# A change to a kernel

A Trainium2 kernel in raw Bass. Each change is traced through the code before it is run; then its result is given, and at the end why.

## The inputs

From the reference program:

~~~python
kernel_name = 'mk_gnn_ffn_d2_gnn_r32_13c8d6'
~~~

The reference program's inputs, by name, type and shape:

~~~text
x: float32 [3125, 256]
src: int32 [53125]
dst: int32 [53125]
edge_attr_16: float32 [53125, 16]
L0_gnn_mW1: float32 [528, 512]
L0_gnn_mb1: float32 [512]
L0_gnn_mW2: float32 [512, 256]
L0_gnn_mb2: float32 [256]
L0_gnn_uW1: float32 [512, 512]
L0_gnn_ub1: float32 [512]
L0_gnn_uW2: float32 [512, 256]
L0_gnn_ub2: float32 [256]
L0_ffn_sW1: float32 [256, 256]
L0_ffn_sb1: float32 [256]
L0_ffn_sW2: float32 [256, 128]
L0_ffn_sb2: float32 [128]
L0_ffn_sW3: float32 [128, 256]
L0_ffn_sb3: float32 [256]
L0_ffn_eW1: float32 [4, 256, 128]
L0_ffn_eb1: float32 [4, 128]
L0_ffn_eW2: float32 [4, 128, 64]
L0_ffn_eb2: float32 [4, 64]
L0_ffn_eW3: float32 [4, 64, 256]
L0_ffn_eb3: float32 [4, 256]
L0_ffn_gW: float32 [256, 4]
L0_ffn_gb: float32 [4]
L1_gnn_W_l1: float32 [256, 256]
L1_gnn_b1: float32 [256]
L1_gnn_W_r1: float32 [256, 256]
L1_gnn_W_l2: float32 [256, 256]
L1_gnn_b2: float32 [256]
L1_gnn_W_r2: float32 [256, 256]
L1_ffn_attention_mask: float32 [8, 1, 1, 128]
L1_ffn_wr: float32 [256, 1]
L1_ffn_br: float32 [1]
L1_ffn_w1: float32 [256, 1024]
L1_ffn_b1: float32 [1024]
L1_ffn_w2: float32 [1024, 256]
L1_ffn_b2: float32 [256]
~~~

## The kernel

This version passes the check below. Parts that the changes do not touch are left out, as marked.

~~~python
from contextlib import ExitStack
import concourse.bass as bass
from concourse import mybir
ALU = mybir.AluOpType
ACT = mybir.ActivationFunctionType
AX = mybir.AxisListType
F32 = mybir.dt.float32
F32R = mybir.dt.float32r
F16 = mybir.dt.float16
BF16 = mybir.dt.bfloat16
I32 = mybir.dt.int32
U32 = mybir.dt.uint32
I16 = mybir.dt.int16
P = 128
N_NODES = 3125
D = 256
KD = D // P
HID = 512
KH = HID // P
N_EDGES = 53125
EDGE_DIM = 16
NT = -(-N_NODES // P)
NPAD = NT * P
EC = -(-N_EDGES // P)
EPAD = EC * P
GROUP = 2 * P
NG = (N_EDGES + NT * (GROUP - 1)) // GROUP
NSLOT = NG * GROUP
NCOL = 2 * NG
REC = 2 + 2 * EDGE_DIM
# ... lines 31 to 40 stand in the diff
    def __init__(self, nc, ctx, prefix=""):
        self.nc, self.ctx, self.prefix, self.sems = nc, ctx, prefix, []
    def sb(self, name, shape, dt=F32):
        return self.ctx.enter_context(self.nc.sbuf_tensor(self.prefix + name, shape, dt))
    def ps(self, name, shape, dt=F32):
        return self.ctx.enter_context(self.nc.psum_tensor(self.prefix + name, shape, dt))
    def sem(self, name):
        self.sems.append(self.nc.alloc_semaphore(self.prefix + name))
        return self.sems[-1]
    def clear_sems(self):
        for sem in self.sems:
            self.nc.sync.sem_clear(sem)
            self.nc.release_semaphore(sem)
class Chain:
    def __init__(self, eng, sem):
        self.eng, self.sem, self.n = eng, sem, 0
    def link(self, ins):
        ins.then_inc(self.sem, 1)
        self.n += 1
        self.eng.wait_ge(self.sem, self.n)
def chunks(eng):
    yield 0
    with eng.Fori(1, NCH) as c:
        yield c
def load_ahead(eng, load, store, after_first=None):
# ... lines 66 to 70 left out
    with eng.Fori(1, NCH - 1) as c:
        load(c + 1)
        store(c)
    store(NCH - 1)
def wait_past(eng, sem, count):
    if not (isinstance(count, int) and count == 0):
        eng.wait_ge(sem, count)
def layer_norm_chunk(dve, done, at, x, xn, stats, small):
    for t in range(CH):
        dve.bn_stats(stats[:, t, :], x[:, t, :]).then_inc(done, 1)
    dve.wait_ge(done, at + CH)
    mean, var, rstd, diff, diff2 = (small[:, n, :] for n in range(5))
    dve.tensor_tensor(mean, stats[:, :, 1], stats[:, :, 4], ALU.add).then_inc(done, 1)
    dve.tensor_tensor(diff, stats[:, :, 1], stats[:, :, 4], ALU.subtract).then_inc(done, 1)
    dve.tensor_tensor(var, stats[:, :, 2], stats[:, :, 5], ALU.add).then_inc(done, 1)
    dve.wait_ge(done, at + CH + 3)
    dve.tensor_scalar(mean, mean, 0.5, None, ALU.mult).then_inc(done, 1)
    dve.tensor_tensor(diff2, diff, diff, ALU.mult).then_inc(done, 1)
    dve.tensor_scalar(var, var, 1.0 / D, EPS, ALU.mult, ALU.add).then_inc(done, 1)
    dve.wait_ge(done, at + CH + 6)
    dve.scalar_tensor_tensor(out=var, in0=diff2, scalar=0.25, in1=var, op0=ALU.mult, op1=ALU.add).then_inc(done, 1)
    dve.wait_ge(done, at + CH + 7)
    bits = rstd.bitcast(I32)
    dve.tensor_scalar(bits, var.bitcast(I32), 1, None, ALU.logical_shift_right).then_inc(done, 1)
    dve.wait_ge(done, at + CH + 8)
    dve.tensor_scalar(bits, bits, -1.0, float(0x5F3759DF), ALU.mult, ALU.add).then_inc(done, 1)
    for n in range(NEWTON):
        first = at + CH + 9 + 4 * n
        dve.wait_ge(done, first)
        dve.tensor_tensor(diff, rstd, rstd, ALU.mult).then_inc(done, 1)
        dve.wait_ge(done, first + 1)
        dve.tensor_tensor(diff, diff, var, ALU.mult).then_inc(done, 1)
        dve.wait_ge(done, first + 2)
        dve.tensor_scalar(diff, diff, -0.5, 1.5, ALU.mult, ALU.add).then_inc(done, 1)
        dve.wait_ge(done, first + 3)
        dve.tensor_tensor(rstd, rstd, diff, ALU.mult).then_inc(done, 1)
    dve.wait_ge(done, at + CH + 9 + 4 * NEWTON)
    for t in range(CH):
        dve.tensor_scalar(xn[:, t, :], x[:, t, :], mean[:, t:t + 1], rstd[:, t:t + 1], ALU.subtract,
                          ALU.mult).then_inc(done, 1)
NEWTON = 4
LN_STEPS = 2 * CH + 9 + 4 * NEWTON
def stage_constants(nc, C):
    with ExitStack() as ctx:
        m = Mem(nc, ctx)
        s_iota, s_done = m.sem("s_iota"), m.sem("s_const")
        with nc.Block() as block:
            @block.gpsimd
            def _(pool):
                pool.iota(C.iota_i[:, :], [[1, P]], base=0, channel_multiplier=0).then_inc(s_iota, 1)
                pool.iota(C.iota_h[:, :], [[1, NCOL]], base=0, channel_multiplier=0,
                          allow_small_or_imprecise_dtypes=True).then_inc(s_iota, 1)
                pool.iota(C.part_i[:, :], [[0, 1]], base=0, channel_multiplier=1).then_inc(s_iota, 1)
            @block.vector
            def _(dve):
# ... lines 126 to 128 left out
                step.link(dve.tensor_copy(C.iota_b[:, :], C.iota_i[:, :]))
                step.link(dve.tensor_copy(C.part_f[:, :], C.part_i[:, :]))
                step.link(dve.tensor_scalar(C.ident[:, :], C.iota_f[:, :], C.part_f[:, 0:1], None, ALU.is_equal))
                step.link(dve.tensor_scalar(C.before[:, :], C.iota_f[:, :], C.part_f[:, 0:1], None, ALU.is_gt))
                step.link(dve.memset(C.ones[:, :], 1.0))
                step.link(dve.memset(C.zeros[:, :], 0.0))
                step.link(dve.memset(C.zeros_w[:, :], 0.0))
def stage_prepare(nc, C, A, S):
    with ExitStack() as ctx:
        m = Mem(nc, ctx)
        key = [m.sb(f"key{k}", [P, EC], I32) for k in range(2)]
# ... lines 140 to 154 stand in the diff
        off = m.sb("off", [P, NT])
        hit = m.sb("hit", [P, NT])
        gk_i = m.sb("gk_i", [P, 2], I32)
        gk = m.sb("gk", [P, 2])
        bkt_f = m.sb("bkt_f", [P, 2])
# ... lines 160 to 175 stand in the diff
        p_out = [m.sb(f"p_out{b}", [P, HID]) for b in range(2)]
        q_out = [m.sb(f"q_out{b}", [P, HID]) for b in range(2)]
        stats = m.sb("stats", [P, CH, 6])
        small = m.sb("small", [P, 5, CH])
# ... lines 180 to 204 stand in the diff
                for k, src in enumerate((A.src, A.dst)):
                    sp.dma_start(key[k][:, :], src.rearrange("(p c) -> p c", c=EC)).then_inc(s_key, 16)
                sp.dma_start(attr[:, :], A.edge_attr.rearrange("(p c) w -> p (c w)", c=EC)).then_inc(s_attr, 16)
                sp.wait_ge(s_fill, 3)
# ... lines 209 to 230 stand in the diff
                pool.memset(fill[:, :, 1:2].bitcast(U32), 0).then_inc(s_fill, 1)
# ... lines 232 to 257 stand in the diff
                act.dma_start(C.bucket[0:1, 0, :], S.bucket.rearrange("(a k) -> a k", a=1)).then_inc(s_bkt_in, 16)
                act.wait_ge(s_bkt, 2)
# ... lines 260 to 315 stand in the diff
                step = Chain(dve, s_dve)
# ... lines 317 to 349 stand in the diff
                    step.link(dve.tensor_copy(grp[:, :], grp_i[:, :]))
                    step.link(dve.tensor_tensor_scan(start[:, :], grp[:, :], grp[:, :], 0.0, ALU.add, ALU.bypass))
# ... lines 352 to 371 stand in the diff
                        step.link(dve.tensor_scalar(hit[:, :], start[:, :], gk[:, j:j + 1], None, ALU.is_le, ALU.add,
# ... lines 373 to 455 stand in the diff
        m = Mem(nc, ctx)
        GB, TB = 4, 8
        G, T = 2 * GB, 2 * TB
        NI = NG // G
        assert NI * G == NG
        p_hl = m.sb("p_hl", [P, NT, 2, HID], F32R)
        w_c, w_ch = m.sb("w_c", [P, HID]), m.sb("w_ch", [P, HID])
        w_cat = m.sb("w_cat", [P, HID], F32R)
        rb = [m.sb(f"rb{b}", [P, GB, 2 * REC]) for b in range(2)]
        wide = [m.sb(f"wide{b}", [P, 2, P]) for b in range(2)]
        hot = [m.sb(f"hot{b}", [P, 2, P]) for b in range(4)]
# ... lines 467 to 473 left out
        s_p, s_p_high, s_p_low = [m.sem(f"e_p{c}") for c in range(NCH)], m.sem("e_p_high"), m.sem("e_p_low")
        s_w, s_rec = m.sem("e_w"), [m.sem(f"e_rec{b}") for b in range(2)]
        s_gath = [m.sem(f"e_gath{b}") for b in range(TB)]
        s_init, s_agg_zero, s_prep = m.sem("e_init"), m.sem("e_agg_zero"), m.sem("e_prep")
        s_wide, s_hot, s_tr, s_trs = m.sem("e_wide"), m.sem("e_hot"), m.sem("e_tr"), m.sem("e_trs")
        s_h, s_add, s_relu, s_sum, s_acc = (
            m.sem(n) for n in ("e_h", "e_add", "e_relu", "e_sum", "e_acc"))
        recs_v = S.recs[0:NSLOT, :].rearrange("(g p j) w -> p g (j w)", p=P, j=2)
# ... lines 482 to 485 left out
        def edges(i, step):
            step(0, True, False)
            with i.Fori(1, NI - 1) as it:
                step(it, False, False)
            step(NI - 1, False, True)
        with nc.Block() as block:
            @block.sync
            def _(sp):
# ... lines 494 to 497 left out
                for r in range(4):
                    sp.dma_start(w_c[16 * r:16 * r + 16, :], A.mW1[c0:c0 + EDGE_DIM, :]).then_inc(s_w, 16)
                for r in range(2):
                    sp.dma_start(w_c[64 + r:65 + r, :], A.mb1.rearrange("(a n) -> a n", a=1)).then_inc(s_w, 16)
                for c in range(NCH):
                    sp.dma_start(p_hl[:, c * CH:(c + 1) * CH, 1, :].bitcast(F32), chunk(S.p, c)).then_inc(s_p[c], 16)
                with sp.Fori(1, NI) as i:
                    for b in range(2):
                        sp.wait_ge(s_add, T * i + TB * b - TB)
                        sp.dma_start(rb[b][:, :, :], recs_v[:, bass.ds(G * i + GB * b, GB), :]).then_inc(s_rec[b], 16)
            @block.gpsimd
            def _(pool):
# ... lines 510 to 514 left out
                def gathers(i, first, last):
                    for b in range(2):
                        pool.wait_ge(s_rec[b], 16 * i + 16)
                        pool.nop(nofuse=True)
                        for r in range(TB):
                            if not (first and b == 0):
                                pool.wait_ge(s_add, T * i + TB * b - TB + r + 1)
                                pool.nop(nofuse=True)
                            at = (r % 2) * REC + 1
                            pool.indirect_dma_start(
                                qg[r][:, :], None, S.q[:, :],
                                bass.IndirectOffsetOnAxis(ap=rb[b][:, r // 2, at:at + 1].bitcast(U32), axis=0)
# ... lines 527 to 529 left out
            def _(act):
                act.wait_ge(s_w, 96)
                act.activation(w_cat[:, :], w_c[:, :], ACT.Copy).then_inc(s_prep, 1)
                act.wait_ge(s_prep, 1)
                act.activation(w_ch[:, :], w_cat[:, :].bitcast(F32), ACT.Copy).then_inc(s_prep, 1)
                for c in range(NCH):
                    act.wait_ge(s_p[c], 16)
                    act.activation(p_hl[:, c * CH:(c + 1) * CH, 0, :], p_hl[:, c * CH:(c + 1) * CH, 1, :].bitcast(F32),
                                   ACT.Copy).then_inc(s_p_high, 1)
                act.wait_ge(s_init, 6)
                def widen(i, q):
                    b = q // GB
                    act.wait_ge(s_rec[b], 16 * i + 16)
                    src = rb[b][:, q % GB, :].rearrange("p (j w) -> p j w", w=REC)[:, :, 2:REC]
                    both = wide[q % 2][:, :, 0:64].rearrange("p j (h w) -> p j h w", h=2)
                    act.activation(both, src.rearrange("p j (a w) -> p j a w", a=1).to_broadcast([P, 2, 2, 32]),
                                   ACT.Copy).then_inc(s_wide, 1)
                def take(i, q):
                    act.wait_ge(s_tr, G * i + q + 1)
                    act.activation(trs[q % 2][:, 0:2, :], p_tr[q % 2][:, 0:2, :], ACT.Copy).then_inc(s_trs, 1)
                    act.activation(trs[q % 2][:, 2:4, :], p_tr[q % 2][:, 2:4, :], ACT.Copy,
# ... lines 551 to 567 left out
            def _(dve):
                dve.memset(C.agg[:, :, :], 0.0).then_inc(s_agg_zero, 1)
                dve.wait_ge(s_prep, 2)
                dve.tensor_tensor(w_cat[32:64, :], w_c[32:64, :], w_ch[32:64, :], ALU.subtract).then_inc(s_prep, 1)
                dve.tensor_tensor(w_cat[64:96, :], w_c[64:96, :], w_ch[64:96, :], ALU.subtract).then_inc(s_prep, 1)
# ... lines 573 to 578 left out
                iota = C.iota_f[:, :].rearrange("p (a n) -> p a n", a=1)
# ... lines 580 to 622 left out
            def _(pe):
                def transposes(i, q):
                    pe.wait_ge(s_wide, G * i + q + 1)
                    pe.wait_ge(s_hot, G * i + q + 1)
                    for j in range(2):
                        pe.transpose(p_tr[q % 2][:, j, :], wide[q % 2][:, j, :], C.ident[:, :])
                    for j in range(2):
                        last = pe.transpose(p_tr[q % 2][:, 2 + j, :], hot[q % 4][:, j, :], C.ident[:, :])
                    last.then_inc(s_tr, 1)
# ... lines 632 to 671 left out
    return nc.values_load_multi_w_load_instructions(ap, engines=[eng.engine], min_val=0, max_val=NT - 1)[1]
# ... lines 673 to 684 left out
def transpose_chunk(pe, c, src, tr, ident, full, empty, blocks=KD):
# ... lines 686 to 691 left out
def take_transposed(act, c, dst, tr, full, empty, blocks=KD):
# ... lines 693 to 696 left out
def chunk(ap, c):
    return ap.rearrange("(t p) d -> p t d", p=P)[:, bass.ds(c * CH, CH), :]
# ... lines 699 to 704 left out
def stage_update(nc, C, A, S):
    with ExitStack() as ctx:
# ... lines 707 to 715 left out
        x, xn, r = m.sb("x", [P, CH, D]), m.sb("xn", [P, CH, D]), m.sb("r", [P, CH, D])
# ... lines 717 to 719 left out
        stats, small = m.sb("stats2", [P, CH, 6]), m.sb("small2", [P, 5, CH])
# ... lines 721 to 724 left out
        tr = [m.ps(f"u_tr{b}", [P, HID]) for b in range(2)]
        hidden, out = Banks(m, "u_h", 4, NA), Banks(m, "u_o", 2, NV)
        s_trf, s_tre = m.sem("u_trf"), m.sem("u_tre")
        s_w, s_zero, s_deg, s_degrow = m.sem("u_w"), m.sem("u_zero"), m.sem("u_deg"), m.sem("u_degrow")
        s_xT, s_x, s_r, s_ln = m.sem("u_xT"), m.sem("u_x"), m.sem("u_r"), m.sem("u_ln")
        s_st = m.sem("u_st")
        with nc.Block() as block:
            @block.sync
            def _(sp):
# ... lines 734 to 756 left out
            def _(pool):
# ... lines 758 to 768 left out
            def _(act):
# ... lines 770 to 790 left out
            def _(dve):
# ... lines 792 to 800 left out
            def _(pe):
# ... lines 802 to 834 left out
def stage_experts(nc, C, A, S):
# ... lines 836 to 839 left out
    with ExitStack() as ctx:
# ... lines 841 to 852 left out
        lg, ex, gt, key, first, second = (m.sb(f"g_{n}", [P, CH, NE]) for n in ("lg", "ex", "gt", "key", "first", "second"))
        c1, c2, c3, c4, c5, c6 = (m.sb(f"g_c{n}", [P, CH, 1]) for n in range(6))
        stats, small = m.sb("stats3", [P, CH, 6]), m.sb("small3", [P, 5, CH])
        NA, NV = 2 * (KS + 1 + 2 * NE), 1 + 3 * CH
        tr = [m.ps(f"m_tr{b}", [P, HID]) for b in range(2)]
        hidden, out = Banks(m, "m_h", 3, NA), Banks(m, "m_o", 3, NV)
        s_w, s_zero, s_x, s_trf, s_tre = (m.sem(f"m_{n}") for n in ("w", "zero", "x", "trf", "tre"))
        s_r, s_ln, s_st = (m.sem(f"m_{n}") for n in ("r", "ln", "st"))
# ... lines 861 to 864 left out
        with nc.Block() as block:
            @block.sync
            def _(sp):
# ... lines 868 to 889 left out
            def _(pool):
# ... lines 891 to 903 left out
            def _(act):
# ... lines 905 to 929 left out
            def _(dve):
# ... lines 931 to 992 left out
            def _(pe):
# ... lines 994 to 1036 left out
def stage_project(nc, C, A, S, layer):
    W_l = A.W_l1 if layer == 0 else A.W_l2
    with ExitStack() as ctx:
# ... lines 1040 to 1044 left out
        tr = [m.ps(f"tr{b}", [P, HID]) for b in range(2)]
        out = Banks(m, "o", 4, CH)
        s_w, s_x, s_trf, s_tre, s_h, s_y_st, s_xT_st = (
            m.sem(n) for n in ("w", "x", "trf", "tre", "h", "y_st", "xT_st"))
        HSTEPS = 3 + CH
        X = 16 if layer == 0 else 1
        with nc.Block() as block:
            @block.sync
            def _(sp):
# ... lines 1054 to 1069 left out
            def _(act):
# ... lines 1071 to 1079 left out
            def _(dve):
                def second_rows(c):
                    at = HSTEPS * c
# ... lines 1083 to 1113 left out
            def _(pe):
# ... lines 1115 to 1126 left out
def stage_neighbours(nc, C, A, S, layer):
    W_r = A.W_r1 if layer == 0 else A.W_r2
    with ExitStack() as ctx:
        m = Mem(nc, ctx, f"nbr{layer}_")
        HB_T, HB_G = 8, 4
# ... lines 1132 to 1138 left out
        hot = [m.sb(f"hot{b}", [P, HB_T, P]) for b in range(2)]
        w_r, xT = m.sb("w_r", [P, KD, D]), m.sb("xT", [P, KD, P])
        p_sum = [m.ps(f"sum{b}", [P, HID]) for b in range(SUMS)]
        p_iota = m.ps("iota", [P, 1, P])
        p_z = m.ps("z", [P, HID])
        s_zero, s_idx, s_hot, s_sum, s_acc = (m.sem(n) for n in ("zero", "idx", "hot", "sum", "acc"))
        s_w, s_xT, s_z, s_z_taken, s_nbr_zero = (m.sem(n) for n in ("w", "xT", "z", "z_taken", "nbr_zero"))
# ... lines 1146 to 1153 left out
        with nc.Block() as block:
            @block.sync
            def _(sp):
# ... lines 1157 to 1163 left out
            def _(pool):
# ... lines 1165 to 1180 left out
            def _(act):
# ... lines 1182 to 1195 left out
            def _(dve):
                dloc = C.dloc[:, :].rearrange("p (c a) -> p c a", a=1)
# ... lines 1198 to 1222 left out
            def _(pe):
# ... lines 1224 to 1254 left out
        xr, r, x3, y, xn = (m.sb(n, [P, CH, D]) for n in ("xr", "r", "x3", "y", "xn"))
        stats, small = m.sb("stats", [P, CH, 6]), m.sb("small", [P, 5, CH])
# ... lines 1257 to 1261 left out
        after = m.sb("after", [P, P])
        counts = m.sb("counts", [P, NT, 3])
        rank, gate = m.sb("rank", [P, NT]), m.sb("gate", [P, NT])
# ... lines 1265 to 1267 left out
        tr = [m.ps(f"tr{b}", [P, HID]) for b in range(2)]
        hidden, out = Banks(m, "h", 4, NA), Banks(m, "o", 2, CH)
        s_w, s_w_sage, s_br, s_xr, s_r, s_deg, s_x3, s_ln, s_weigh = (
            m.sem(n) for n in ("w", "w_sage", "br", "xr", "r", "deg", "x3", "ln", "weigh"))
        s_xn_st, s_xn, s_trf, s_tre, s_sum, s_b2 = (m.sem(n) for n in ("xn_st", "xn", "trf", "tre", "sum", "b2"))
        s_route, s_row, s_row_in, s_dve, s_out, s_st = (
            m.sem(n) for n in ("route", "row", "row_in", "dve", "out", "st"))
# ... lines 1275 to 1422 left out
        C, S = Names(), Names()
        C.iota_i = m.sb("iota_i", [P, P], I32)
        C.iota_f = m.sb("iota_f", [P, P])
        C.iota_b = m.sb("iota_b", [P, P], F16)
        C.iota_h = m.sb("iota_h", [P, NCOL], I16)
        C.part_i = m.sb("part_i", [P, 1], I32)
        C.part_f = m.sb("part_f", [P, 1])
        C.ident = m.sb("ident", [P, P])
        C.before = m.sb("before", [P, P])
        C.ones = m.sb("ones", [P, P])
        C.zeros = m.sb("zeros", [P, P], F16)
        C.zeros_w = m.sb("zeros_w", [P, NCOL], F16)
        C.bucket = m.sb("bucket", [1, 2, NG], I32)
        C.gidx = m.sb("gidx", [P, NCOL], U32)
        C.dloc = m.sb("dloc", [P, NCOL])
        def dram(name, shape, dt=F32):
            return nc.dram_tensor(name, shape, dt).ap()
        S.recs = dram("recs_d", [NSLOT + EC, REC])
        S.bucket, S.bucket2 = dram("bucket_d", [NG], I32), dram("bucket2_d", [NG], I32)
        S.xn, S.xn1, S.xn2, S.xn3, S.x1, S.x2, S.y = (
            dram(f"{n}_d", [NPAD, D]) for n in ("xn", "xn1", "xn2", "xn3", "x1", "x2", "y"))
        S.xnT, S.xT = dram("xnT_d", [D, NPAD]), dram("xT_d", [D, NPAD])
        S.p, S.q = dram("p_d", [NPAD, HID]), dram("q_d", [NPAD, HID])
        S.deg, S.route = dram("deg_d", [NPAD]), dram("route_d", [NPAD])
# ... lines 1447 to 1485 left out
    A, arrays = Names(), {}
# ... lines 1487 to 1493 left out
~~~

## The check

Each version is built for the chip and then run in the instruction-level simulator with its race detector on. The run must end, and the outputs must be finite and agree with the reference within bounds. A version can fail by a data race, a semaphore race, a deadlock, NaN or inf, wrong values, a read of memory that it has not written, or a refusal by the build. The simulator fills memory that was never written with NaN and refuses most reads of bytes that still belong to an earlier tile.

## Change 1, to the kernel above

~~~diff
--- before.py
+++ after.py
@@ -31,10 +31,11 @@
 CH = 5
 NCH = NT // CH
 EPS = 1e-5
-HB = 8
-UNROLL = HB
-TAB = EC // NT // UNROLL * UNROLL
-BATCH = 8
+TC = 8
+TBUF = 4
+PIECES = 2 * KD + CH
+PLEAD = 3
+APARTS = 8
 class Names:
     pass
 class Mem:
@@ -140,15 +141,17 @@
         hi_i = m.sb("hi_i", [P, EC], I32)
         hi16 = [m.sb(f"hi16_{k}", [P, EC], I16) for k in range(2)]
         lo_i = m.sb("lo_i", [P, EC], I32)
-        pos = m.sb("pos", [P, EC])
         pad_pos = m.sb("pad_pos", [P, EC])
         iota_c = m.sb("iota_c", [P, EC])
         slot_src = m.sb("slot_src", [P, EC], U32)
         slot_dst = m.sb("slot_dst", [P, EC], I32)
-        lane, col = m.sb("lane", [P, EC]), m.sb("col", [P, EC])
-        val = m.sb("val", [P, 2, EC])
-        ends = m.sb("ends", [P, NT + 1])
+        odd = m.sb("odd", [P, EC])
+        col = m.sb("col", [P, EC])
+        lane = m.sb("lane", [P, EC, 1], F16)
+        val = m.sb("val", [P, EC, 2, 1], F16)
+        zero = m.sb("zero", [P, 1])
         cnt = m.sb("cnt", [P, NT])
+        before_own = m.sb("before_own", [P, NT])
         grp_i = m.sb("grp_i", [P, NT], I32)
         grp = m.sb("grp", [P, NT])
         start = m.sb("start", [P, NT])
@@ -160,16 +163,17 @@
         bkt_i = m.sb("bkt_i", [P, 2], I32)
         recs = m.sb("recs", [P, EC, REC])
         fill = m.sb("fill", [P, 29, REC])
-        stage = [m.sb(f"stage{b}", [P, BATCH, REC]) for b in range(2)]
-        stage_pos = [m.sb(f"stage_pos{b}", [P, BATCH], U32) for b in range(2)]
-        lane_one = [m.sb(f"lane_one{b}", [P, P], F16) for b in range(HB)]
-        lane_hot = [m.sb(f"lane_hot{b}", [P, 2, P], F16) for b in range(HB)]
-        col_hot = [m.sb(f"col_hot{b}", [P, NCOL], F16) for b in range(HB)]
-        member = m.sb("member", [P, NT, EC], BF16)
-        rank = m.sb("rank", [P, NT, EC])
+        with ExitStack() as sorting:
+            o = Mem(nc, sorting)
+            member = o.sb("member", [P, NT, EC], BF16)
+            rank = o.sb("rank", [P, NT, EC])
+        lane_one = [m.sb(f"lane_one{b}", [P, TC, 1, P], F16) for b in range(2)]
+        lane_hot = [m.sb(f"lane_hot{b}", [P, TC, 2, P], F16) for b in range(TBUF)]
+        col_hot = [m.sb(f"col_hot{b}", [P, TC, NCOL], F16) for b in range(TBUF)]
+        spare = m.sb("spare", [P, 2 * 1024])
         with ExitStack() as early:
             attr = Mem(nc, early).sb("attr", [P, EC * EDGE_DIM])
-        xc = m.sb("xc", [P, CH, D])
+        xc = [m.sb(f"xc{b}", [P, CH, D]) for b in range(2)]
         xnc = m.sb("xnc", [P, CH, D])
         xtc = m.sb("xtc", [P, KD, CH * P])
         w_pq = m.sb("w_pq", [P, 2, KD, HID])
@@ -180,25 +184,25 @@
         acc = [m.ps(f"acc{k}", [P, HID]) for k in range(2)]
         tr = [m.ps(f"tr{k}", [P, HID]) for k in range(2)]
         pq = [[m.ps(f"pq{h}{b}", [P, HID]) for b in range(2)] for h in range(2)]
+        place_sum = pq[0][0]
         s_key, s_attr, s_fill, s_filled = m.sem("s_key"), m.sem("s_attr"), m.sem("s_fill"), m.sem("s_filled")
-        s_padkey = m.sem("s_padkey")
         s_iota = m.sem("s_iota_c")
         s_dve = m.sem("s_dve")
+        s_members = m.sem("s_members")
         s_cnt, s_sum = m.sem("s_cnt"), m.sem("s_sum")
+        s_masked, s_pos = m.sem("s_masked"), m.sem("s_pos")
         s_high, s_low = m.sem("s_high"), m.sem("s_low")
-        s_order = m.sem("s_order")
-        s_staged = m.sem("s_staged")
-        s_scat = [m.sem(f"s_scat{b}") for b in range(2)]
-        s_lane, s_col, s_scaled = m.sem("s_lane"), m.sem("s_col"), m.sem("s_scaled")
-        s_hot_used, s_table = m.sem("s_hot_used"), m.sem("s_table")
+        s_order, s_scat = m.sem("s_order"), m.sem("s_scat")
+        s_lane, s_hot, s_hot_used, s_table = m.sem("s_lane"), m.sem("s_hot"), m.sem("s_hot_used"), m.sem("s_table")
         s_bkt, s_bkt_out, s_bkt_in = m.sem("s_bkt"), m.sem("s_bkt_out"), m.sem("s_bkt_in")
-        s_w, s_x = m.sem("s_w"), m.sem("s_x")
+        s_w, s_x = m.sem("s_w"), [m.sem(f"s_x{b}") for b in range(2)]
         s_ln = m.sem("s_ln")
         s_tr, s_xt = m.sem("s_tr"), m.sem("s_xt")
         s_pq, s_p, s_q = m.sem("s_pq"), m.sem("s_p"), m.sem("s_q")
         s_pst, s_qst = [m.sem(f"s_pst{b}") for b in range(2)], [m.sem(f"s_qst{b}") for b in range(2)]
         s_xnst, s_xtst = m.sem("s_xnst"), m.sem("s_xtst")
-        s_stage = [m.sem(f"s_stage{b}") for b in range(2)]
+        def halves(k, h):
+            return (2 * k + h, 4 * P if h == 0 else P)
         with nc.Block() as block:
             @block.sync
             def _(sp):
@@ -209,22 +213,30 @@
                 recs_v = S.recs[0:NSLOT, :].rearrange("(n p r) w -> n p (r w)", p=P, r=29)
                 for n in range(NSLOT // (29 * P)):
                     sp.dma_start(recs_v[n], fill[:, :, :].rearrange("p r w -> p (r w)")).then_inc(s_filled, 16)
-                sp.wait_ge(s_low, 1)
-                sp.wait_ge(s_order, 1)
+                sp.wait_ge(s_low, APARTS)
                 for h in range(2):
                     sp.dma_start(w_pq[:, h, :, :],
                                  A.mW1[h * D:(h + 1) * D, :].rearrange("(k p) n -> p k n", p=P)).then_inc(s_w, 16)
-                sp.wait_ge(s_order, 2)
-                def fill_stages(i):
-                    for b in range(2):
-                        at = (2 * i + b) * BATCH
-                        wait_past(sp, s_scat[b], 16 * BATCH * i)
-                        sp.dma_start(stage[b][:, :, :].rearrange("p c w -> p (c w)"),
-                                     recs[:, bass.ds(at, BATCH), :].rearrange("p c w -> p (c w)")).then_inc(s_stage[b], 16)
-                        sp.dma_start(stage_pos[b][:, :], slot_src[:, bass.ds(at, BATCH)]).then_inc(s_stage[b], 16)
-                fill_stages(0)
-                with sp.Fori(1, EC // (2 * BATCH)) as i:
-                    fill_stages(i)
+                for c in range(2):
+                    sp.dma_start(xc[c][:, :, :], chunk(A.x, c)).then_inc(s_x[c], 16)
+                for c in range(NCH):
+                    sp.wait_ge(s_ln, LN_STEPS * c + LN_STEPS)
+                    sp.dma_start(chunk(S.xn, c), xnc[:, :, :]).then_inc(s_xnst, 16)
+                    if c + 2 < NCH:
+                        sp.dma_start(xc[c % 2][:, :, :], chunk(A.x, c + 2)).then_inc(s_x[c % 2], 16)
+                    sp.wait_ge(s_xt, 4 * c + 4)
+                    sp.dma_start(S.xnT.rearrange("(k p) n -> p k n", p=P)[:, :, bass.ds(c * CH * P, CH * P)],
+                                 xtc[:, :, :]).then_inc(s_xtst, 16)
+                    for t in range(CH * c, CH * c + CH):
+                        sp.wait_ge(s_p, t + 1)
+                        sp.dma_start(S.p[bass.ds(t * P, P), :], p_out[t % 2][:, :]).then_inc(s_pst[t % 2], 16)
+                        sp.wait_ge(s_q, t + 1)
+                        sp.dma_start(S.q[bass.ds(t * P, P), :], q_out[t % 2][:, :]).then_inc(s_qst[t % 2], 16)
+                for b in range(2):
+                    sp.wait_ge(s_pst[b], 16 * ((NT + 1 - b) // 2))
+                    sp.wait_ge(s_qst[b], 16 * ((NT + 1 - b) // 2))
+                sp.wait_ge(s_xnst, 16 * NCH)
+                sp.wait_ge(s_xtst, 16 * NCH)
             @block.gpsimd
             def _(pool):
                 pool.memset(fill[:, :, 0:1], -1.0).then_inc(s_fill, 1)
@@ -232,26 +244,30 @@
                 pool.memset(fill[:, :, 2:REC], 0.0).then_inc(s_fill, 1)
                 pool.iota(lo_i[:, :], [[1, EC]], base=NSLOT, channel_multiplier=0).then_inc(s_iota, 1)
                 pool.iota(gk_i[:, :], [[1, 2]], base=0, channel_multiplier=2).then_inc(s_iota, 1)
-                pool.wait_ge(s_attr, 16)
-                pool.wait_ge(s_high, 1)
-                pool.tensor_tensor(recs[:, :, 2 + EDGE_DIM:REC], attr[:, :].rearrange("p (c w) -> p c w", w=EDGE_DIM),
-                                   recs[:, :, 2:2 + EDGE_DIM], ALU.subtract).then_inc(s_low, 1)
+                pool.wait_ge(s_members, 1)
+                for n in range(APARTS):
+                    part = slice(n * (EC // APARTS), (n + 1) * (EC // APARTS))
+                    pool.wait_ge(s_high, n + 1)
+                    pool.tensor_tensor(recs[:, part, 2 + EDGE_DIM:REC],
+                                       attr[:, :].rearrange("p (c w) -> p c w", w=EDGE_DIM)[:, part, :],
+                                       recs[:, part, 2:2 + EDGE_DIM], ALU.subtract).then_inc(s_low, 1)
                 pool.wait_ge(s_filled, 16 * (NSLOT // (29 * P)))
-                with pool.Fori(0, EC // (2 * BATCH)) as i:
-                    for b in range(2):
-                        pool.wait_ge(s_stage[b], 32 * i + 32)
-                        pool.nop(nofuse=True)
-                        for j in range(BATCH):
-                            pool.indirect_dma_start(
-                                S.recs[:, :], bass.IndirectOffsetOnAxis(ap=stage_pos[b][:, j:j + 1], axis=0),
-                                stage[b][:, j, :], None).then_inc(s_scat[b], 16)
-                for b in range(2):
-                    pool.wait_ge(s_scat[b], 16 * BATCH * (EC // (2 * BATCH)))
+                pool.wait_ge(s_low, APARTS)
+                pool.wait_ge(s_order, 1)
+                pool.nop(nofuse=True)
+                for c in range(EC):
+                    pool.indirect_dma_start(
+                        S.recs[:, :], bass.IndirectOffsetOnAxis(ap=slot_src[:, c:c + 1], axis=0),
+                        recs[:, c, :], None).then_inc(s_scat, 16)
+                pool.wait_ge(s_scat, 16 * EC)
             @block.scalar
             def _(act):
                 act.wait_ge(s_attr, 16)
-                act.activation(recs[:, :, 2:2 + EDGE_DIM].bitcast(F32R),
-                               attr[:, :].rearrange("p (c w) -> p c w", w=EDGE_DIM), ACT.Copy).then_inc(s_high, 1)
+                for n in range(APARTS):
+                    part = slice(n * (EC // APARTS), (n + 1) * (EC // APARTS))
+                    act.activation(recs[:, part, 2:2 + EDGE_DIM].bitcast(F32R),
+                                   attr[:, :].rearrange("p (c w) -> p c w", w=EDGE_DIM)[:, part, :],
+                                   ACT.Copy).then_inc(s_high, 1)
                 act.wait_ge(s_bkt, 1)
                 act.dma_start(S.bucket.rearrange("(p j) -> p j", j=2), bkt_i[0:NG // 2, :]).then_inc(s_bkt_out, 16)
                 act.wait_ge(s_bkt_out, 16)
@@ -260,56 +276,23 @@
                 act.dma_start(S.bucket2.rearrange("(p j) -> p j", j=2), bkt_i[0:NG // 2, :]).then_inc(s_bkt_out, 16)
                 act.wait_ge(s_bkt_out, 32)
                 act.dma_start(C.bucket[0:1, 1, :], S.bucket2.rearrange("(a k) -> a k", a=1)).then_inc(s_bkt_in, 16)
-                def scaled(c, b):
-                    act.wait_ge(s_lane, c + 1)
-                    for k in range(2):
-                        act.activation(lane_hot[b][:, k, :], lane_one[b][:, :], ACT.Copy,
-                                       scale=val[:, k, bass.ds(c, 1)]).then_inc(s_scaled, 1)
-                x_v = A.x.rearrange("(t p) d -> p t d", p=P)
-                act.wait_ge(s_low, 1)
-                for c in chunks(act):
-                    wait_past(act, s_ln, LN_STEPS * c)
-                    act.dma_start(xc[:, :, :], x_v[:, bass.ds(c * CH, CH), :]).then_inc(s_x, 16)
-                    act.wait_ge(s_ln, LN_STEPS * c + LN_STEPS)
-                    act.dma_start(S.xn.rearrange("(t p) d -> p t d", p=P)[:, bass.ds(c * CH, CH), :],
-                                  xnc[:, :, :]).then_inc(s_xnst, 16)
-                    wait_past(act, s_xtst, 16 * c)
+                for c in range(NCH):
+                    if c > 0:
+                        act.wait_ge(s_xtst, 16 * c)
                     for k in range(KD):
                         for h in range(2):
-                            w = 4 * P if h == 0 else P
-                            act.wait_ge(s_tr, 4 * c + 2 * k + h + 1)
+                            n, w = halves(k, h)
+                            act.wait_ge(s_tr, 4 * c + n + 1)
                             act.activation(xtc[:, k, 4 * P * h:4 * P * h + w], tr[h][:, 0:w],
                                            ACT.Copy).then_inc(s_xt, 1)
-                    act.wait_ge(s_xt, 4 * c + 4)
-                    act.dma_start(S.xnT.rearrange("(k p) n -> p k n", p=P)[:, :, bass.ds(c * CH * P, CH * P)],
-                                  xtc[:, :, :]).then_inc(s_xtst, 16)
-                    def take_projections(t):
-                        b, uses = t % 2, (CH + 1 - t % 2) // 2
-                        act.wait_ge(s_pq, 2 * CH * c + 2 * t + 1)
-                        wait_past(act, s_pst[b], 16 * (uses * c + t // 2))
-                        act.activation(p_out[b][:, :], pq[0][b][:, :], ACT.Copy).then_inc(s_p, 1)
-                        act.wait_ge(s_pq, 2 * CH * c + 2 * t + 2)
-                        wait_past(act, s_qst[b], 16 * (uses * c + t // 2))
-                        act.activation(q_out[b][:, :], pq[1][b][:, :], ACT.Copy).then_inc(s_q, 1)
-                        act.wait_ge(s_q, CH * c + t + 1)
-                        act.dma_start(S.q[bass.ds((c * CH + t) * P, P), :], q_out[b][:, :]).then_inc(s_qst[b], 16)
-                        act.wait_ge(s_p, CH * c + t + 1)
-                        act.dma_start(S.p[bass.ds((c * CH + t) * P, P), :], p_out[b][:, :]).then_inc(s_pst[b], 16)
-                    for t in range(CH):
-                        with act.Fori(0, TAB // UNROLL) as g:
-                            for h in range(UNROLL):
-                                scaled((CH * c + t) * TAB + UNROLL * g + h, h % HB)
-                        if t > 0:
-                            take_projections(t - 1)
-                    take_projections(CH - 1)
-                with act.Fori(NT * TAB // UNROLL, EC // UNROLL) as g:
-                    for h in range(UNROLL):
-                        scaled(UNROLL * g + h, h % HB)
-                for b in range(2):
-                    act.wait_ge(s_pst[b], 16 * NCH * ((CH + 1 - b) // 2))
-                    act.wait_ge(s_qst[b], 16 * NCH * ((CH + 1 - b) // 2))
-                act.wait_ge(s_xnst, 16 * NCH)
-                act.wait_ge(s_xtst, 16 * NCH)
+                    for t in range(CH * c, CH * c + CH):
+                        act.wait_ge(s_pq, t + 1)
+                        if t >= 2:
+                            act.wait_ge(s_pst[t % 2], 16 * (t // 2))
+                        act.activation(p_out[t % 2][:, :], pq[0][t % 2][:, :], ACT.Copy).then_inc(s_p, 1)
+                        if t >= 2:
+                            act.wait_ge(s_qst[t % 2], 16 * (t // 2))
+                        act.activation(q_out[t % 2][:, :], pq[1][t % 2][:, :], ACT.Copy).then_inc(s_q, 1)
                 act.wait_ge(s_bkt_in, 32)
             @block.vector
             def _(dve):
@@ -317,33 +300,35 @@
                 dve.wait_ge(s_iota, 2)
                 step.link(dve.tensor_copy(iota_c[:, :], lo_i[:, :]))
                 step.link(dve.tensor_copy(gk[:, :], gk_i[:, :]))
+                step.link(dve.memset(zero[:, :], 0.0))
                 for k in range(2):
                     dve.wait_ge(s_key, 32)
-                    dve.tensor_scalar(hi_i[:, :], key[k][:, :], 7, None, ALU.logical_shift_right).then_inc(s_dve, 1)
-                    dve.tensor_scalar(lo_i[:, :], key[k][:, :], P - 1, None, ALU.bitwise_and).then_inc(s_dve, 1)
-                    step.n += 2
-                    dve.wait_ge(s_dve, step.n)
-                    dve.tensor_copy(hi16[k][:, :], hi_i[:, :]).then_inc(s_dve, 1)
-                    if k == 0:
-                        dve.tensor_copy(recs[:, :, 0], lo_i[:, :]).then_inc(s_dve, 1)
-                        dve.tensor_scalar(val[:, 0, :], key[0][:, :], float(-NPAD // 2), None, ALU.add).then_inc(s_dve, 1)
-                        dve.tensor_copy(recs[:, :, 1].bitcast(I32), key[1][:, :]).then_inc(s_dve, 1)
-                        step.n += 4
-                    else:
-                        dve.tensor_scalar(val[:, 1, :], lo_i[:, :], 1.0, None, ALU.add).then_inc(s_dve, 1)
-                        step.n += 2
-                    dve.wait_ge(s_dve, step.n)
+                    step.link(dve.tensor_scalar(hi_i[:, :], key[k][:, :], 7, None, ALU.logical_shift_right))
+                    step.link(dve.tensor_copy(hi16[k][:, :], hi_i[:, :]))
                     for b in range(NT):
                         dve.tensor_scalar(member[:, b, :], hi16[k][:, :], float(b), None, ALU.is_equal).then_inc(s_dve, 1)
                     step.n += NT
                     dve.wait_ge(s_dve, step.n)
+                    if k == 0:
+                        dve.sem_inc(s_members, 1)
                     flat = member[:, :, :].rearrange("p b c -> p (b c)")
                     step.link(dve.tensor_tensor_scan(rank[:, :, :].rearrange("p b c -> p (b c)"), flat, flat, 0.0,
                                                      ALU.add, ALU.bypass))
-                    step.link(dve.memset(ends[:, 0:1], 0.0))
-                    step.link(dve.tensor_copy(ends[:, 1:NT + 1], rank[:, :, EC - 1]))
-                    step.link(dve.tensor_tensor(cnt[:, :], ends[:, 1:NT + 1], ends[:, 0:NT], ALU.subtract))
+                    ends = rank[:, :, EC - 1]
+                    dve.tensor_tensor(cnt[:, 0:1], ends[:, 0:1], zero[:, :], ALU.add).then_inc(s_dve, 1)
+                    dve.tensor_tensor(cnt[:, 1:NT], ends[:, 1:NT], ends[:, 0:NT - 1], ALU.subtract).then_inc(s_dve, 1)
+                    step.n += 2
+                    dve.wait_ge(s_dve, step.n)
                     dve.sem_inc(s_cnt, 1)
+                    step.link(dve.tensor_scalar(lo_i[:, :], key[k][:, :], P - 1, None, ALU.bitwise_and))
+                    step.link(dve.scalar_tensor_tensor(out=before_own[:, :], in0=cnt[:, :], scalar=-1.0, in1=ends,
+                                                       op0=ALU.add, op1=ALU.subtract))
+                    step.link(dve.scalar_tensor_tensor(out=pad_pos[:, :], in0=hi16[k][:, :], scalar=float(NT),
+                                                       in1=iota_c[:, :], op0=ALU.is_equal, op1=ALU.mult))
+                    if k == 0:
+                        dve.tensor_copy(recs[:, :, 0], lo_i[:, :]).then_inc(s_dve, 1)
+                        dve.tensor_copy(recs[:, :, 1].bitcast(I32), key[1][:, :]).then_inc(s_dve, 1)
+                        step.n += 2
                     dve.wait_ge(s_sum, k + 1)
                     step.link(dve.tensor_scalar(grp_i[:, :], acc[1][:, 0:NT], float(GROUP - 1), None, ALU.add))
                     step.link(dve.tensor_scalar(grp_i[:, :], grp_i[:, :], 8, None, ALU.logical_shift_right))
@@ -352,20 +337,10 @@
                     step.link(dve.tensor_tensor(start[:, :], start[:, :], grp[:, :], ALU.subtract))
                     step.link(dve.scalar_tensor_tensor(out=off[:, :], in0=start[:, :], scalar=float(GROUP),
                                                        in1=acc[0][:, 0:NT], op0=ALU.mult, op1=ALU.add))
-                    step.link(dve.tensor_tensor(off[:, :], off[:, :], ends[:, 0:NT], ALU.subtract))
-                    step.link(dve.tensor_scalar(off[:, :], off[:, :], -1.0, None, ALU.add))
+                    step.link(dve.tensor_tensor(off[:, :], off[:, :], before_own[:, :], ALU.add))
                     for b in range(NT):
                         dve.scalar_tensor_tensor(out=rank[:, b, :], in0=rank[:, b, :], scalar=off[:, b:b + 1],
-                                                 in1=member[:, b, :], op0=ALU.add, op1=ALU.mult).then_inc(s_dve, 1)
-                    step.n += NT
-                    dve.wait_ge(s_dve, step.n)
-                    step.link(dve.tensor_reduce(pos[:, :], rank[:, :, :].rearrange("p b c -> p c b"), AX.X, ALU.add))
-                    step.link(dve.scalar_tensor_tensor(out=pad_pos[:, :], in0=hi16[k][:, :], scalar=float(NT),
-                                                       in1=iota_c[:, :], op0=ALU.is_equal, op1=ALU.mult))
-                    slot = slot_src if k == 0 else slot_dst
-                    step.link(dve.tensor_tensor(slot[:, :], pos[:, :], pad_pos[:, :], ALU.add))
-                    if k == 0:
-                        dve.sem_inc(s_order, 2)
+                                                 in1=member[:, b, :], op0=ALU.add, op1=ALU.mult).then_inc(s_masked, 1)
                     if k == 1:
                         dve.wait_ge(s_bkt_in, 16)
                     for j in range(2):
@@ -373,83 +348,105 @@
                                                     accum_out=bkt_f[:, j:j + 1]))
                     step.link(dve.tensor_scalar(bkt_i[:, :], bkt_f[:, :], -1.0, None, ALU.add))
                     dve.sem_inc(s_bkt, 1)
+                    dve.wait_ge(s_pos, k + 1)
+                    slot = slot_src if k == 0 else slot_dst
+                    step.link(dve.tensor_tensor(slot[:, :], place_sum[:, 0:EC], pad_pos[:, :], ALU.add))
+                    if k == 0:
+                        dve.sem_inc(s_order, 1)
+                step.link(dve.tensor_scalar(val[:, :, 0, 0], key[0][:, :], float(-NPAD // 2), None, ALU.add))
+                step.link(dve.tensor_scalar(val[:, :, 1, 0], lo_i[:, :], 1.0, None, ALU.add))
                 step.link(dve.tensor_scalar(lo_i[:, :], slot_dst[:, :], 1, P - 1, ALU.logical_shift_right, ALU.bitwise_and))
-                step.link(dve.tensor_copy(lane[:, :], lo_i[:, :]))
+                step.link(dve.tensor_copy(lane[:, :, 0], lo_i[:, :]))
                 step.link(dve.tensor_scalar(lo_i[:, :], slot_dst[:, :], 8, 1, ALU.logical_shift_right, ALU.logical_shift_left))
                 step.link(dve.tensor_scalar(hi_i[:, :], slot_dst[:, :], 1, None, ALU.bitwise_and))
                 step.link(dve.tensor_copy(col[:, :], lo_i[:, :]))
-                step.link(dve.tensor_copy(pos[:, :], hi_i[:, :]))
-                step.link(dve.tensor_tensor(col[:, :], col[:, :], pos[:, :], ALU.add))
-                def hot(c, b):
-                    dve.wait_ge(s_hot_used, c + 1)
-                    dve.tensor_scalar(lane_one[b][:, :], C.iota_b[:, :], lane[:, bass.ds(c, 1)], None,
+                step.link(dve.tensor_copy(odd[:, :], hi_i[:, :]))
+                step.link(dve.tensor_tensor(col[:, :], col[:, :], odd[:, :], ALU.add))
+                dve.wait_ge(s_low, APARTS)
+                iota = C.iota_b[:, :].rearrange("p (a b n) -> p a b n", a=1, b=1)
+                def normalize(c):
+                    dve.wait_ge(s_x[c % 2], 16 * (c // 2) + 16)
+                    if c > 0:
+                        dve.wait_ge(s_xnst, 16 * c)
+                        dve.wait_ge(s_tr, 4 * c)
+                    layer_norm_chunk(dve, s_ln, LN_STEPS * c, xc[c % 2], xnc, stats, small)
+                def hot(g):
+                    cols, b = slice(TC * g, TC * g + TC), g % TBUF
+                    if g >= TBUF:
+                        dve.wait_ge(s_hot_used, g - TBUF + 1)
+                    dve.tensor_tensor(lane_one[g % 2][:, :, :, :], iota.to_broadcast([P, TC, 1, P]),
+                                      lane[:, cols, :].rearrange("p c (a b) -> p c a b", a=1).to_broadcast([P, TC, 1, P]),
                                       ALU.is_equal).then_inc(s_lane, 1)
-                    dve.tensor_scalar(col_hot[b][:, :], C.iota_h[:, :], col[:, bass.ds(c, 1)], None,
-                                      ALU.is_equal).then_inc(s_col, 1)
-                dve.wait_ge(s_low, 1)
-                for c in chunks(dve):
-                    dve.wait_ge(s_x, 16 * c + 16)
-                    wait_past(dve, s_xnst, 16 * c)
-                    wait_past(dve, s_tr, 4 * c)
-                    layer_norm_chunk(dve, s_ln, LN_STEPS * c, xc, xnc, stats, small)
-                    for t in range(CH):
-                        with dve.Fori(0, TAB // UNROLL) as g:
-                            for b in range(UNROLL):
-                                hot((CH * c + t) * TAB + UNROLL * g + b, b % HB)
-                with dve.Fori(NT * TAB // UNROLL, EC // UNROLL) as g:
-                    for b in range(UNROLL):
-                        hot(UNROLL * g + b, b % HB)
+                    for j in range(TC):
+                        dve.tensor_scalar(col_hot[b][:, j, :], C.iota_h[:, :], col[:, TC * g + j:TC * g + j + 1], None,
+                                          ALU.is_equal).then_inc(s_dve, 1)
+                    step.n += TC
+                    dve.wait_ge(s_lane, g + 1)
+                    dve.tensor_tensor(lane_hot[b][:, :, :, :], lane_one[g % 2][:, :, :, :].to_broadcast([P, TC, 2, P]),
+                                      val[:, cols, :, :].to_broadcast([P, TC, 2, P]), ALU.mult).then_inc(s_hot, 1)
+                for g in range(EC // TC):
+                    if (g + 1) % PIECES == 1 and g // PIECES < NCH:
+                        normalize(g // PIECES)
+                    hot(g)
                 dve.wait_ge(s_table, 2)
-                done = step
-                done.link(dve.tensor_scalar(C.gidx[:, :], acc[0][:, 0:NCOL], float(NPAD // 2), None, ALU.add))
-                done.link(dve.tensor_scalar(C.dloc[:, :], acc[1][:, 0:NCOL], -1.0, None, ALU.add))
+                step.link(dve.tensor_scalar(C.gidx[:, :], acc[0][:, 0:NCOL], float(NPAD // 2), None, ALU.add))
+                step.link(dve.tensor_scalar(C.dloc[:, :], acc[1][:, 0:NCOL], -1.0, None, ALU.add))
             @block.tensor
             def _(pe):
                 for k in range(2):
                     pe.wait_ge(s_cnt, k + 1)
                     pe.matmul(acc[0][:, 0:NT], C.before[:, :], cnt[:, :], start=True, stop=True)
                     pe.matmul(acc[1][:, 0:NT], C.ones[:, :], cnt[:, :], start=True, stop=True).then_inc(s_sum, 1)
-                def place(c, b):
-                    pe.wait_ge(s_col, c + 1)
-                    pe.wait_ge(s_scaled, 2 * c + 2)
-                    for k in range(2):
-                        last = pe.matmul(acc[k][:, 0:NCOL], lane_hot[b][:, k, :], col_hot[b][:, :], start=False,
-                                         stop=False)
+                    for b in range(NT):
+                        pe.wait_ge(s_masked, NT * k + b + 1)
+                        last = pe.matmul(place_sum[:, 0:EC], C.ident[:, :], rank[:, b, :], start=(b == 0), stop=(b == NT - 1))
+                    last.then_inc(s_pos, 1)
+                def place(g):
+                    b = g % TBUF
+                    pe.wait_ge(s_hot, g + 1)
+                    for j in range(TC):
+                        for k in range(2):
+                            last = pe.matmul(acc[k][:, 0:NCOL], lane_hot[b][:, j, k, :], col_hot[b][:, j, :], start=False,
+                                             stop=False)
                     last.then_inc(s_hot_used, 1)
                 def edge_of_table(first):
                     for k in range(2):
                         last = pe.matmul(acc[k][:, 0:NCOL], C.zeros[:, :], C.zeros_w[:, :], start=first, stop=not first)
                     last.then_inc(s_table, 1)
-                pe.wait_ge(s_bkt, 2)
+                def transposes(c, k, h):
+                    n, _ = halves(k, h)
+                    if n == 0:
+                        pe.wait_ge(s_ln, LN_STEPS * c + LN_STEPS)
+                    if c > 0 or k > 0:
+                        pe.wait_ge(s_xt, 4 * c + n - 1)
+                    for t in range(4) if h == 0 else range(4, CH):
+                        last = pe.transpose(tr[h][:, (t % 4) * P:(t % 4 + 1) * P], xnc[:, t, k * P:(k + 1) * P],
+                                            C.ident[:, :])
+                    last.then_inc(s_tr, 1)
+                def project(c, t):
+                    n = CH * c + t
+                    if t == 0:
+                        pe.wait_ge(s_xt, 4 * c + 4)
+                    if c == 0 and t == 0:
+                        pe.wait_ge(s_w, 32)
+                    for h, freed in enumerate((s_p, s_q)):
+                        if n >= 2:
+                            pe.wait_ge(freed, n - 1)
+                        for k in range(KD):
+                            last = pe.matmul(pq[h][n % 2][:, :], xtc[:, k, t * P:(t + 1) * P], w_pq[:, h, k, :],
+                                             start=(k == 0), stop=(k == KD - 1))
+                    last.then_inc(s_pq, 1)
+                def piece(n):
+                    c, at = divmod(n, PIECES)
+                    if at < 2 * KD:
+                        transposes(c, at // 2, at % 2)
+                    else:
+                        project(c, at - 2 * KD)
                 edge_of_table(True)
-                pe.sem_inc(s_hot_used, HB)
-                pe.wait_ge(s_w, 32)
-                for c in chunks(pe):
-                    for k in range(KD):
-                        for h in range(2):
-                            if k == 0 and h == 0:
-                                pe.wait_ge(s_ln, LN_STEPS * c + LN_STEPS)
-                            tiles = range(4) if h == 0 else range(4, CH)
-                            wait_past(pe, s_xt, 4 * c + 2 * k + h - 1 if k else 4 * c)
-                            for t in tiles:
-                                last = pe.transpose(tr[h][:, (t % 4) * P:(t % 4 + 1) * P],
-                                                    xnc[:, t, k * P:(k + 1) * P], C.ident[:, :])
-                            last.then_inc(s_tr, 1)
-                    for t in range(CH):
-                        with pe.Fori(0, TAB // UNROLL) as g:
-                            for b in range(UNROLL):
-                                place((CH * c + t) * TAB + UNROLL * g + b, b % HB)
-                        if t == 0:
-                            pe.wait_ge(s_xt, 4 * c + 4)
-                        for h, freed in enumerate((s_p, s_q)):
-                            wait_past(pe, freed, CH * c + max(t - 1, 0))
-                            for k in range(KD):
-                                last = pe.matmul(pq[h][t % 2][:, :], xtc[:, k, t * P:(t + 1) * P], w_pq[:, h, k, :],
-                                                 start=(k == 0), stop=(k == KD - 1))
-                            last.then_inc(s_pq, 1)
-                with pe.Fori(NT * TAB // UNROLL, EC // UNROLL) as g:
-                    for b in range(UNROLL):
-                        place(UNROLL * g + b, b % HB)
+                for g in range(EC // TC):
+                    place(g)
+                    if 0 <= g - PLEAD < PIECES * NCH:
+                        piece(g - PLEAD)
                 edge_of_table(False)
 def stage_edge_network(nc, C, A, S):
     with ExitStack() as ctx:
~~~

### Trace

1. Hunks in order.
- Constants: HB, UNROLL, TAB and BATCH go. TC=8, TBUF=4, PIECES=9, PLEAD=3 and APARTS=8 come.
- Buffers: pos, ends and the stage tiles go. odd, zero, before_own and 4-D F16 lane/val come.
- Scratch: member and rank move into an `ExitStack` named sorting that closes before lane_one, lane_hot, col_hot, spare, attr and xc are allocated.
- PSUM: place_sum aliases pq[0][0]. New semaphores are s_members, s_masked, s_pos and s_hot; s_x is split in two.
- sync: x, xn, xnT, p and q traffic moves here, after `sp.wait_ge(s_low, APARTS)`.
- gpsimd: split into 8 parts, then 416 direct scatters from recs.
- scalar: split into 8 parts, then evacuation.
- vector: position sums go to PE; batched one-hots.
- tensor: identity sums, place(g), and projections cut into pieces.

2. Numbers. EC = ceil(53125/128) = 416, NT = 25, NG = 59500//256 = 232, NCOL = 464. EC/APARTS = 52 and EC/TC = 52, both exact. PIECES*NCH = 45, so pieces run at g = 3..47, inside 52.

3. Does the freed sorting space hold everything that may be touched early? The passing code already relies on such reuse: attr sits in `early`, is closed, and xc follows with a wait on s_low. Bytes per partition from the base of sorting:
- member 25*416*2 = 20800, at [0, 20800).
- rank 25*416*4 = 41600, at [20800, 62400).
- After closing: lane_one 2*(8*128*2) = 4096, lane_hot 4*(8*2*128*2) = 16384, col_hot 4*(8*464*2) = 29696, a sum of 50176.
- spare 2*1024*4 = 8192, giving 58368.
- attr 416*16*4 = 26624, at [58368, 84992).

All sizes are multiples of 32, so rounding to 32 adds nothing. attr therefore starts 4032 bytes before rank ends. The overlap is columns 0..62 of attr against the end of rank block 22 and all of blocks 23 and 24.

4. Who touches the overlap, and when? sync issues `sp.dma_start(attr[:, :], ...).then_inc(s_attr, 16)` near its start. vector waits `s_key` 32, builds member, then runs `tensor_tensor_scan(rank...)` over all 10400 elements. No printed vector wait before the scan names s_attr, s_high or s_low. The waits there are s_iota, s_key and s_dve, and the first vector wait on s_low is `dve.wait_ge(s_low, APARTS)` after both k passes. The attr DMA write and the scan write share bytes with no order. Sharing a queue with the key DMAs would not help: the Trainium skill's DMA page says completion is not FIFO per issuing engine, and the key semaphore says nothing of attr.

5. The readers: `act.activation(recs[:, part, ...], attr...)` waits only for s_attr. Parts 0 and 1 read columns 0..103, covering the overlap. gpsimd waits `s_members` 1 and s_high. s_members is raised just before the scan issues, so the gpsimd read of attr part 0 is positively released alongside the scan that overwrites it. If the DMA lands late, rank's last blocks hold attributes and cnt is wrong; if it lands early, recs may take ranks. Either way unordered accesses exist.

6. Does xc share the defect? attr closes, so xc[0] is at [58368, 63488), again over rank's last 4032 bytes. sync loads it after s_low reaches 8. The old `sp.wait_ge(s_order, 1)` and `(s_order, 2)` are gone. s_low comes from scalar and gpsimd and does not depend on either masking pass, so `rank[:, b, :]` for b = 22..24, read by PE as the moving operand, can be overwritten by x. This is a second race. w_pq lies past both xc, xnc and xtc, from 58368 + 4*5120 = 78848, clear of rank.

7. The low reuse: lane_one, lane_hot and col_hot overlay member and rank. vector first writes them in hot(0), after `dve.wait_ge(s_pos, k + 1)` with k=1. s_pos fires on the last of 25 PE sums, and the PE page says matmuls complete in program order. Closed.

8. place_sum: 416 fp32 fit a bank of 512. `start=(b == 0)` clears, the rest add. At k=1 PE first waits s_cnt 2, raised after vector linked the slot_src read of place_sum. Project(0,0) into that bank comes after s_hot, later than the k=1 read. Closed.

9. Arithmetic: before_own = (cnt-1)-ends = -ends of the previous bucket - 1, matching the removed two subtractions. The masked rank sum over b gives the old pos. Scan restart at k=1 follows s_pos 1, so PE reads of rank are done. val as F16 holds -1600..1600 and 1..128 exactly.

10. Ring waits: g=4 in hot waits s_hot_used 1, from place(0); the last, g=51, waits 48. No cycle: normalize(1) at g=9 wants s_tr 4, given by piece 3 at g=6; its s_xnst 16 comes from sync after s_ln of chunk 0. Place(6) needs only s_hot 7, already raised.

11. Transposes: c=1, k=0, h=0 waits s_xt 3, the count after tr[0]'s last evacuation (n=2). k=1 h=1 of chunk 0 waits 2, after n=1. Project t=2 waits s_p 1 and s_q 1. p_out at t=2 waits s_pst[0] 16; at t=24 it waits 192, the twelve earlier stores. xc[0] reload for chunk 2 follows s_ln of chunk 0. All close.

12. Space: the sorting peak shrinks into about 58 KiB plus later tiles, and the visible sum stays well below 208 KiB, though some tiles are unprinted. No new operand breaks a PSUM or engine rule: gpsimd touches only SBUF.

13. Weighing: steps 4 to 6 give overlaps that exist on every schedule, because no semaphore joins the attr load and its readers with the rank scan. The race detector should meet this before any output comparison. Wrong values would be the later symptom. The forecast is a data race in stage_prepare over the 4032 bytes shared by rank with attr, then with xc[0].

Verdict before the run: it fails with a data race (chance of passing: 5 in 100).

### Result

The version failed with a data race.

~~~text
RaceCondition: Single-core race (core 0)
WRITE(rank) without proper synchronization with prior op WRITE(attr) that updates s_attr to 16, but this WRITE only waited on s_attr >= 0. The prior op is SDMA packets on HWDGE queue of SP (qSPDynamicHW) engines 0,1,2,3,4,5,6,7,8,9,10,11,12,13,14,15 (#2 on engine 0).
Prior Instruction I-92 :  SP DMACopy out=[dt.float32@attr_set:[[6656, 128], [1, 6656]]] in=[dt.float32@in_edge_attr_set:[[6656, 128], [1, 6656]]] queue=qSPDynamicHW mode=Copy oob_is_err=True cce_op=AluOpType.bypass single_packet=False ant_dge_precooked=True  update:S[s_attr]+=16
Current Instruction I-1747 : DVE TensorScalarPtr out=[dt.float32@rank_set:[[10400, 128], [1, 10400]]] in=[dt.bfloat16@member_set:[[10400, 128], [1, 10400]], 0, dt.bfloat16@member_set:[[10400, 128], [1, 10400]]] op0=AluOpType.add reverse0=False op1=AluOpType.bypass reverse1=False apply_transpose=False is_tensor_scalar_addr=False is_scalar_tensor_tensor=True is_tensor_tensor_scan=True negate_second_output=False  update:S[s_dve]++1
~~~

## Trying a fix

Steps 3 and 4 found this fault: I-92 is the SP load of `attr`, starting at byte 58368, and I-1747 is the scan writing `rank` up to 62400 with `s_attr >= 0`. Raising `spare` to 12288 bytes separates them, and cures step 6's `xc[0]` overlap too.

~~~diff
--- before.py
+++ after.py
@@ -171,5 +171,5 @@
         lane_hot = [m.sb(f"lane_hot{b}", [P, TC, 2, P], F16) for b in range(TBUF)]
         col_hot = [m.sb(f"col_hot{b}", [P, TC, NCOL], F16) for b in range(TBUF)]
-        spare = m.sb("spare", [P, 2 * 1024])
+        spare = m.sb("spare", [P, 3 * 1024])
         with ExitStack() as early:
             attr = Mem(nc, early).sb("attr", [P, EC * EDGE_DIM])
~~~

With 50176 + 12288 = 62464, `attr` and every tile after it start 64 bytes past the end of `rank`, so the early load and the `xc` loads need no new wait. The peak grows by 4096 bytes, to about 188 KiB by the printed shapes, under 208 KiB. The remaining risk is a later fault that the first one hid, such as the release of `col_hot` through `s_hot`, which rests on VectorE finishing in order. Chance of passing: 88 in 100.

The patched version passed the check.

The pass confirms that `attr` over `rank` was the reported fault; the patched version was not run on a chip. The patch cures it by separating the bytes, with no new wait, and gives up 4096 bytes per partition. By the printed code, waits could serve instead, though none was run: `s_low` at `APARTS` before the first scan, and `s_pos` at 2 before the first `xc` loads. A wait for `s_attr` alone before the scan would not be enough, because the scan could still overwrite `attr` before its readers had finished. In the forecast, "every tile after it start 64 bytes past" holds only for `attr` and `xc[0]`; the later ones start higher.

## Why change 1 failed

The deciding rule comes from the code and the run: two accesses to shared bytes by unsynchronized agents, at least one of them a write, must be ordered, here by semaphore waits, or moved to separate bytes. The Trainium skill's DMA page adds that only the full 16 means the data landed.

A chip would be exposed too: the bytes are physically shared, and either writer may spoil the other's data. Which one wins was not run. In the first kernel `member` and `rank` stayed allocated on the stage's own context, so `attr` could not reach them.

The trace in hindsight. Steps 3 and 4 decided it: the 4032-byte overlap recounts correctly, and the missing wait is the one the run reports.

Step 1 is false in "4-D F16 lane/val": `lane` is `[P, EC, 1]`, three dimensions; only `val` has four. Step 12 is false in "about 58 KiB": 58368 bytes is 57 KiB.

The races of the gpsimd and scalar readers of step 5 and the `xc` race of step 6 were not reported, since the check stopped at the scan. Both rest on the same 4032 bytes. The patched version has neither, as `attr` and `xc[0]` start at 62464. Its pass, with the schedule's code and waits unchanged, agrees with the closings in steps 7 to 11.

To carry over. When scratch tiles move into a scope that closes early, add up in bytes where each later tile lands, and for every tile that starts below the old end find the waits that order its writes and reads, DMA loads included, against the scratch's writers and readers.
